# A change to a kernel

A Trainium2 kernel in raw Bass. Each change is traced through the code before it is run; then its result is given, and at the end why.

## The inputs

The reference program's inputs, by name, type and shape:

~~~text
L0_attn_x: float32 [8, 512, 128]
L0_attn_w_q: float32 [128, 1024]
L0_attn_w_kv: float32 [128, 2048]
L0_attn_w_out: float32 [1024, 128]
L0_attn_b_out: float32 [128]
L0_attn_sort_w: float32 [1, 12, 128, 64]
L0_ffn_attn_nw: float32 [128]
L0_ffn_attn_nb: float32 [128]
L0_ffn_wg: float32 [128, 8]
L0_ffn_inter_w: float32 [8, 128, 512]
L0_ffn_inter_b: float32 [8, 512]
L0_ffn_output_w: float32 [8, 512, 128]
L0_ffn_output_b: float32 [8, 128]
L0_ffn_res_inter_w: float32 [128, 512]
L0_ffn_res_inter_b: float32 [512]
L0_ffn_res_output_w: float32 [512, 128]
L0_ffn_res_output_b: float32 [128]
L0_ffn_res_coef: float32 [128, 2]
~~~

## The kernel

This version passes the check below. Parts that the changes do not touch are left out, as marked.

~~~python
from contextlib import ExitStack
import concourse.bass as bass
from concourse import mybir
F32 = mybir.dt.float32
BF16 = mybir.dt.bfloat16
I32 = mybir.dt.int32
ALU = mybir.AluOpType
ACT = mybir.ActivationFunctionType
AX_X = mybir.AxisListType.X
P = 128
TILES = 32
D = 128
DH = 64
HEADS = 16
LOCAL_HEADS = 4
SORT_HEADS = HEADS - LOCAL_HEADS
BUCKETS = 64
W = 8
SEQ = BUCKETS * W
TURNS = 4
TOK = 2 * SEQ
CHUNKS = 4
UNITS = 16
GROUPS = 8
WIN = 10 * W
WIDE = 12 * W
HALF = 32
HALF_WIDE = 9 * W
PAD = W + SEQ + 3 * W
EXPERTS = 8
CAP = 512
INTER = 512
ROW_RB1 = EXPERTS * INTER // P
ROW_NW = ROW_RB1 + INTER // P
ROW_NB = ROW_NW + 1
VEC = ROW_NB + 1
OUT_OF_SEQUENCE = -1.0e30
INVERSE_ROOT_SEED = 0x5F3759DF
PART = TILES // TURNS
ROW = D + 4
BLOCK = PART * ROW
def view(t, part, nparts, offset, dims):
    row = t.shape[1]
    return bass.AP(tensor=t, offset=part * row + offset, ap=[[row, nparts]] + dims)
def layer_norm_stats(nc, link, x, stats, small, n, eps, var_ready, wide=PART, at=0):
    for t in range(n):
        last = nc.vector.bn_stats(stats[:, 6 * t:6 * t + 6], x(t))
    link(last)
    st = stats[:, 0:6 * n].rearrange("p (t s) -> p s t", s=6)
    mean, _, a, b, v = (small[:, i * wide + at:i * wide + at + n] for i in range(5))
    nc.vector.tensor_tensor(a, st[:, 1, :], st[:, 4, :], ALU.add)
    nc.vector.tensor_tensor(b, st[:, 1, :], st[:, 4, :], ALU.subtract)
    link(nc.vector.tensor_tensor(v, st[:, 2, :], st[:, 5, :], ALU.add))
    nc.vector.tensor_scalar(mean, a, 0.5, None, ALU.mult)
    nc.vector.tensor_scalar(v, v, 1.0 / D, eps, ALU.mult, ALU.add)
    link(nc.vector.tensor_tensor(b, b, b, ALU.mult))
    nc.vector.scalar_tensor_tensor(v, b, 0.25, v, ALU.mult, ALU.add).then_inc(var_ready, 1)
def layer_norm_scale(nc, link, small, n, wide=PART):
    _, rstd, a, b, v = (small[:, i * wide:i * wide + n] for i in range(5))
    link(nc.vector.tensor_scalar(a.bitcast(I32), v.bitcast(I32), 1, None, ALU.logical_shift_right))
    link(nc.vector.tensor_scalar(rstd.bitcast(I32), a.bitcast(I32), -1, INVERSE_ROOT_SEED, ALU.mult, ALU.add))
    nc.vector.tensor_scalar(a, v, -0.5, None, ALU.mult)
    for _ in range(3):
        link(nc.vector.tensor_tensor(b, rstd, rstd, ALU.mult))
        link(nc.vector.tensor_tensor(b, b, a, ALU.mult))
        link(nc.vector.scalar_tensor_tensor(rstd, b, 1.5, rstd, ALU.add, ALU.mult))
def layer_norm_rows(nc, small, out, x, n, wide=PART):
    for t in range(n):
        last = nc.vector.tensor_scalar(out(t), x(t), small[:, t:t + 1], small[:, wide + t:wide + t + 1],
                                       ALU.subtract, ALU.mult)
    return last
EMPTIED_BY = {"xt": "act", "at": "act", "gates": "dve", "prefix": "dve", "feats": "act", "v": "act", "k": "act", "rt": "act", "q": "act", "kn": "act", "vr": "act",
              "logits": "dve", "kr": "dve", "out": "dve"}
NEXT_AFTER = {("softmax", 0): [("next norm", "stats")], ("softmax", 8): [("next norm", 0)], ("values", 8): [("next norm", 1)],
              ("softmax", 10): [("next bias",)]}
NORM_AFTER = {("softmax", 1): [("ffn norm", "x1")], ("softmax", 3): [("ffn norm", "scale y")],
# ... lines 77 to 84 left out
    def four(name, c):
        return [(name, c, n) for n in range(4)]
# ... lines 87 to 124 left out
def first_plan():
    four = range(4)
    return ([("v", 0, n) for n in four] + [("feats", g) for g in range(3)] + [("k", 0, n) for n in four] +
            [("logits", 0), ("logits", 1), ("R",)] + [("q", 0, n) for n in four])
class Banks:
    def __init__(self, steps, base, it=None, per_turn=None):
        self.order = [s for s in steps if s[0] in EMPTIED_BY]
        self.base, self.it, self.per_turn = base, it, per_turn
        self.count = {"full": 0, "act": 0, "dve": 0}
        self.nth = {}
        for job in self.order:
            who = EMPTIED_BY[job[0]]
            self.nth[job] = (self.count["full"], self.count[who])
            self.count["full"] += 1
            self.count[who] += 1
    def value(self, which, n):
        v = self.base[which] + n
        return v if self.it is None else self.it * self.per_turn[which] + v
    def total(self):
        return {k: self.base[k] + self.count[k] for k in self.base}
def dispatch_tensors(nc, A):
    if "disp" not in A:
        A["disp"] = nc.dram_tensor("disp", (EXPERTS * CAP + TOK, ROW), F32, kind="Internal").ap()
        A["moe"] = nc.dram_tensor("moe", (TILES * P + EXPERTS * CAP, D), F32, kind="Internal").ap()
        A["at"] = nc.dram_tensor("at", (TURNS, P, TOK), F32, kind="Internal").ap()
    return A["disp"], A["moe"], A["at"]
def residual_weights(x_sb):
    return x_sb[:, 0:INTER], x_sb[:, INTER:INTER + INTER // P * D]
class Gating:
    LINKS = 15
    def __init__(self, nc, ctx, tag, n):
        def sb(name, cols, dt=F32):
            return ctx.enter_context(nc.sbuf_tensor(f"{name}_{tag}", [P, cols], dt))
        E = EXPERTS
# ... lines 159 to 169 left out
    def bcast(self, col, k):
        return col.unsqueeze(2).to_broadcast([P, self.n, k])
    def make_constants(self, link):
        g, E, n = self.nc.gpsimd, EXPERTS, self.n
        g.memset(self.upper[:, :], 1.0)
        g.memset(self.ones[:, :], 1.0)
        g.memset(self.chosen_bf[:, :], 0.0)
        g.iota(self.slot_i[:, :], pattern=[[P, n]], base=E * CAP, channel_multiplier=1)
        g.iota(self.counts_i[:, 0:E], pattern=[[-1, E]], base=E, channel_multiplier=0)
        link(g.iota(self.counts_i[:, E:2 * E], pattern=[[CAP, E]], base=0, channel_multiplier=0))
        link(g.affine_select(out=self.upper[:, :], in_=self.upper[:, :], compare_op=ALU.is_gt, fill=0.0, base=0,
                             pattern=[[1, P]], channel_multiplier=-1))
        g.tensor_copy(self.spare[:, :], self.slot_i[:, :])
        g.tensor_copy(self.rank[:, :], self.counts_i[:, 0:E])
        g.tensor_copy(self.first_slot[:, :], self.counts_i[:, E:2 * E])
    def shift(self, link, logits):
        v, E, n = self.nc.vector, EXPERTS, self.n
        lg = logits[:, 0:n * (E + 2)].rearrange("p (t e) -> p t e", e=E + 2)
        v.tensor_reduce(self.gmax, lg[:, :, 0:E], AX_X, ALU.max)
        link(v.tensor_reduce(self.cmax, lg[:, :, E:E + 2], AX_X, ALU.max))
        v.tensor_tensor(self.gt[:, :, 0:E], lg[:, :, 0:E], self.bcast(self.gmax, E), ALU.subtract)
        return v.tensor_tensor(self.gt[:, :, E:E + 2], lg[:, :, E:E + 2], self.bcast(self.cmax, 2), ALU.subtract)
    def choose(self, link, live):
        v, E, n, gt = self.nc.vector, EXPERTS, self.n, self.gt
        rank = view(self.rank, 0, P, 0, [[0, n], [1, E]])
        w1 = self.work1[:, :].rearrange("p (t e) -> p t e", e=E)
        w2 = self.work2[:, :].rearrange("p (t e) -> p t e", e=E)
# ... lines 197 to 209 left out
    def prefix(self, bank):
        t, E, n = self.nc.tensor, EXPERTS, self.n
        t.matmul(bank[:, 0:(n + 1) * E], self.upper[:, :], self.chosen_bf[:, :], start=True, stop=False)
        for k in range(1, n + 1):
            last = t.matmul(bank[:, k * E:(n + 1) * E], self.ones[:, :], self.chosen_bf[:, 0:(n + 1 - k) * E],
                            start=False, stop=(k == n))
        return last
    def locate(self, link, bank, carry):
        v, E, n = self.nc.vector, EXPERTS, self.n
        w2 = self.work2[:, :].rearrange("p (t e) -> p t e", e=E)
        link(v.tensor_tensor(w2, bank[:, 0:n * E].rearrange("p (t e) -> p t e", e=E),
                             carry.unsqueeze(1).to_broadcast([P, n, E]), ALU.add))
        return v.tensor_tensor(carry, carry, bank[:, n * E:(n + 1) * E], ALU.add)
    def slots(self, link, share_out, c0_out):
        v, E, n, gt = self.nc.vector, EXPERTS, self.n, self.gt
        w1 = self.work1[:, :].rearrange("p (t e) -> p t e", e=E)
        w2 = self.work2[:, :].rearrange("p (t e) -> p t e", e=E)
# ... lines 227 to 238 left out
def attention_block(nc, ctx, x_sb, ident, vecs, w_gate, base_dram, A):
    def sb(name, cols, dt=F32):
        return ctx.enter_context(nc.sbuf_tensor(name, [P, cols], dt))
    def psum(name, cols):
        return ctx.enter_context(nc.psum_tensor(name, [P, cols], F32))
    def sem(name):
        return ctx.enter_context(nc.semaphore(name))
# ... lines 246 to 259 left out
    KEYS = 2 * TOK + 64
# ... lines 261 to 278 left out
    bn = sb("bn", 6 * PART)
    ln_small = sb("ln_small", 10 * PART)
# ... lines 281 to 283 left out
    G = Gating(nc, ctx, "a", PART)
# ... lines 285 to 288 left out
    WORK_BANKS = 3
# ... lines 290 to 292 left out
    ps_o = psum("ps_o", 512)
# ... lines 294 to 299 left out
    consts_ready = sem("consts_ready")
# ... lines 301 to 304 left out
    base_ready = sem("base_ready")
    rows_ready = sem("rows_ready")
# ... lines 307 to 318 left out
    var_ready = sem("var_ready")
# ... lines 320 to 348 left out
    o_full = sem("o_full")
    o_done = sem("o_done")
    xg = x_sb[:, :].rearrange("p (t r) -> p t r", r=ROW)[:, PART:, 0:D]
    WIDE_LN = 2 * PART
    yr = y_rows[:, :].rearrange("p (t r) -> p t r", r=ROW)
    def x_tiles(block, t, n):
        cols = x_sb[:, bass.ds(block * BLOCK + t * ROW, n * ROW)]
        return cols.rearrange("p (t r) -> p t r", r=ROW)[:, :, 0:D]
    FIRST, TURN, LAST = first_plan(), plan(range(CHUNKS), True), plan(range(CHUNKS), False)
# ... lines 358 to 360 left out
    def first_banks():
        return Banks(FIRST, before_first)
    def turn_banks(it):
        return Banks(TURN, before_turns, it, per_turn)
    def last_banks():
        return Banks(LAST, {k: before_turns[k] + (TURNS - 1) * per_turn[k] for k in per_turn})
    def own_keys(c, pp, cols):
        return view(keys, 0, P, (2 * KEYS if c % 2 else 0) + pp * TOK, cols)
    def own_first(c):
        return c % 2 == 0
    def mixed_keys(pp, cols):
        return view(keys, 0, P, KEYS + pp * TOK, cols)
    def spread(u):
        if u < 4:
            shape, src, m, n = (GROUPS, 4, 24), [[24, GROUPS], [0, 4], [1, 24]], (mask_loc, [[0, GROUPS], [24, 4], [1, 24]]), WIDE
        else:
            a = 2 * GROUPS
            shape, src, m, n = (a, W, W), [[W, a], [0, W], [1, W]], (mask_sort, [[0, a], [W, W], [1, W]]), P
        return nc.vector.tensor_tensor(p_wide[:, 0:GROUPS * n].rearrange("p (a m b) -> p a m b", m=shape[1], b=shape[2]),
                                       view(probs, 0, P, 0, src), view(m[0], 0, P, 0, m[1]), ALU.mult)
    def full(eng, banks, job):
        eng.wait_ge(work_full, banks.value("full", banks.nth[job][0] + 1))
    def emptied(eng, banks, job):
        who = EMPTIED_BY[job[0]]
        eng.wait_ge(work_act if who == "act" else work_dve, banks.value(who, banks.nth[job][1] + 1))
    def bank(banks, job):
        o = banks.nth[job][0] % WORK_BANKS * 512
        return work[:, o:o + 512]
# ... lines 389 to 392 left out
        def load_x(i):
            sp.dma_start(xg[:, PART * i:PART * (i + 1), :], xd[:, PART * i:PART * (i + 1), :]).then_inc(x_loaded[i], 16)
# ... lines 395 to 411 left out
        def local_values(banks):
            emptied(sp, banks, ("v", 0, 3))
            for b in range(2):
                for g in range(GROUPS):
                    lo = 1 if g == 0 else 0
                    hi = 9 if g == GROUPS - 1 else 10
                    src = BUCKETS * b + GROUPS * g - 1
                    sp.dma_start(view(vals[0], lo * W, (hi - lo) * W, (b * GROUPS + g) * 256, [[1, 256]]),
                                 view(v_nat, src + lo, hi - lo, 0, [[256, W], [1, 256]])).then_inc(loc_loaded, 16)
# ... lines 421 to 449 left out
        w1, w2 = residual_weights(x_sb)
# ... lines 451 to 461 left out
        def link(ins):
            done[0] += 1
            ins.then_inc(pool_chain, 1)
            pool.wait_ge(pool_chain, done[0])
# ... lines 466 to 505 left out
        def add_bias(block):
            xv = x_tiles(block, 0, PART)
            nc.gpsimd.tensor_tensor(xv, xv, view(bias_out, 0, P, 0, [[0, PART], [1, D]]), ALU.add).then_inc(x_biased, 1)
# ... lines 509 to 539 left out
        def transposed(n):
            act.wait_ge(xt_full, n + 1)
            src = work[:, n * 512:n * 512 + 512]
            nc.scalar.copy(xn_cur[:, n * 512:n * 512 + 512], src)
            nc.scalar.copy(view(xn_turned, 0, P, 64 * n, [[P, W], [1, 64]]), src.rearrange("p (u t) -> p t u", t=W)).then_inc(xt_done, 1)
        def turn(it, steps, banks):
            def empty(job, dst, src):
                full(act, banks, job)
                nc.scalar.copy(dst, src).then_inc(work_act, 1)
# ... lines 549 to 635 left out
    def _(dve):
        done = [0]
        def link(ins):
            done[0] += 1
            ins.then_inc(dve_chain, 1)
            dve.wait_ge(dve_chain, done[0])
        def normalise_first():
            dve.wait_ge(x_loaded[0], 16)
            layer_norm_stats(nc, link, lambda t: xg[:, t, :], bn, ln_small, PART, 1e-5, var_ready, WIDE_LN)
            dve.wait_ge(var_ready, 1)
            layer_norm_scale(nc, link, ln_small, PART, WIDE_LN)
            for half in range(2):
                t0 = 4 * half
                layer_norm_rows(nc, ln_small[:, 4 * half:], lambda t: xn_nat[:, (t0 + t) * D:(t0 + t + 1) * D],
                                lambda t: xg[:, t0 + t, :], 4, WIDE_LN).then_inc(xn_ready, 1)
            dve.wait_ge(xn_ready, 2)
        def bucket_sums():
            nc.vector.tensor_reduce(xsum_cur[:, :], xn_cur[:, :].rearrange("p (b w) -> p b w", w=W), AX_X,
                                    ALU.add).then_inc(xsum_ready, 1)
        def turn(it, steps, banks):
            rmax, rsum, rinv = (rstat[:, 16 * k:16 * k + SORT_HEADS] for k in range(3))
            hs = [(0, 8), (8, 12)]
            R_LINKS = 4
            NORM_LINKS = 2 * (3 + 11) + 3
            def rlink(k, ins):
                ins.then_inc(r_link, 1)
                dve.wait_ge(r_link, it * R_LINKS + (R_LINKS + k + 1))
# ... lines 663 to 683 left out
            def shifted_scores(u):
# ... lines 685 to 701 left out
                dve.wait_ge(s_done, it * UNITS + (u + 1))
                nc.vector.tensor_reduce(dst, src, AX_X, ALU.add).then_inc(picked, 1)
                dve.wait_ge(picked, it * UNITS + (u + 1))
                if u < 4:
                    nc.vector.tensor_tensor(sv, sv, edge[:, :], ALU.add).then_inc(edge_done, 1)
                    dve.wait_ge(edge_done, it * 4 + (u + 1))
                nc.vector.tensor_reduce(stat[:, 0:GROUPS], sv3, AX_X, ALU.max).then_inc(max_done, 1)
# ... lines 709 to 711 left out
            def probabilities(u):
                k = 24 if u < 4 else 16
                sv3 = shifted[:, 0:GROUPS * k].rearrange("p (g k) -> p g k", k=k)
                dve.wait_ge(exped, it * UNITS + (u + 1))
                nc.vector.tensor_reduce(stat[:, GROUPS:2 * GROUPS], sv3, AX_X, ALU.add).then_inc(sum_done, 1)
                dve.wait_ge(sum_done, it * UNITS + (u + 1))
                nc.vector.reciprocal(stat[:, 2 * GROUPS:3 * GROUPS], stat[:, GROUPS:2 * GROUPS]).then_inc(inv_done, 1)
# ... lines 719 to 726 left out
            def norm_link(ins):
                norm_links[0] += 1
                ins.then_inc(norm_chain, 1)
                dve.wait_ge(norm_chain, it * NORM_LINKS + norm_links[0])
            def ffn_norm(part):
                def x(t):
                    return x_sb[:, bass.ds(it * BLOCK + t * ROW, D)]
                def y(t):
                    return yr[:, t, 0:D]
# ... lines 736 to 740 left out
                elif part == "y":
                    dve.wait_ge(rows_free, it + 1)
                    layer_norm_rows(nc, ln_small, y, x, PART, WIDE_LN).then_inc(y_ready, 1)
                elif part == "of y":
                    dve.wait_ge(y_ready, it + 1)
# ... lines 746 to 749 left out
                else:
                    dve.wait_ge(base_ready, it + 1)
                    layer_norm_rows(nc, ln_small, y, y, PART, WIDE_LN).then_inc(rows_ready, 1)
            def next_norm(part):
                def x(t):
                    return x_sb[:, bass.ds((it + 2) * BLOCK + t * ROW, D)]
                if part == "stats":
                    layer_norm_stats(nc, norm_link, x, bn, ln_small, PART, 1e-5, next_var, WIDE_LN, PART)
                    dve.wait_ge(next_var, it + 1)
                else:
                    layer_norm_rows(nc, ln_small[:, PART + 4 * part:], lambda t: xn_nat[:, (4 * part + t) * D:(4 * part + t + 1) * D],
                                    lambda t: x(4 * part + t), 4, WIDE_LN).then_inc(xn_ready, 1)
            gate_links = [0]
            def gate_link(ins):
                gate_links[0] += 1
                ins.then_inc(gate_chain, 1)
                dve.wait_ge(gate_chain, it * Gating.LINKS + gate_links[0])
# ... lines 767 to 780 left out
            for step in steps:
# ... lines 782 to 804 left out
                elif step[0] == "out":
# ... lines 806 to 810 left out
                    nc.vector.tensor_tensor(xs, xs, bank(banks, step).rearrange("p (t d) -> p t d", d=D),
                                            ALU.add).then_inc(work_dve, 1)
        normalise_first()
        dve.wait_ge(xt_done, 2)
        bucket_sums()
        dve.wait_ge(consts_ready, 1)
        turn(-1, FIRST, first_banks())
        dve.wait_ge(consts_ready, 2)
        for i in range(1, TURNS):
            dve.wait_ge(x_loaded[i], 16)
# ... lines 821 to 824 left out
    def _(pe):
        def transposed(n):
            pe.wait_ge(xn_ready, n + 1)
            for t in range(4):
                T = 4 * n + t
                last = nc.tensor.transpose(work[:, T * P:T * P + P], xn_nat[:, T * D:T * D + D], ident[:, :])
            last.then_inc(xt_full, 1)
        def turn(it, steps, banks):
            def free_bank(job):
                n = banks.nth[job][0]
                if n >= WORK_BANKS:
                    emptied(pe, banks, banks.order[n - WORK_BANKS])
                elif n == 0 and steps is not FIRST:
                    pe.wait_ge(work_act, banks.value("act", 0))
                    pe.wait_ge(work_dve, banks.value("dve", 0))
                return bank(banks, job)
# ... lines 841 to 863 left out
            def to_keys(u):
                pe.wait_ge(p_spread, it * UNITS + (u + 1))
                if u:
                    pe.wait_ge(e_done, it * UNITS + u)
                n = WIDE if u < 4 else P
                for g in range(GROUPS):
                    last = nc.tensor.transpose(ps_e[0:n, g * P:g * P + P], p_wide[:, g * n:g * n + n], ident[:, :])
                last.then_inc(e_full, 1)
            def values(u):
# ... lines 873 to 879 left out
                if u:
                    pe.wait_ge(o_done, it * UNITS + u)
                n = P if c else WIN
                for g in range(GROUPS):
                    for j in range(2):
                        o = (b * GROUPS + g) * 256 + (2 * pp + j) * 64
                        p = p_t[u % 2][0:n, g * P:(g + 1) * P].rearrange("k (h j q) -> k j h q", h=2, j=2)
                        last = nc.tensor.matmul(ps_o[64 * j:64 * j + 64, g * 64:g * 64 + 64], vals[c % 2][0:n, o:o + 64],
                                                p[:, j], start=True, stop=True)
                last.then_inc(o_full, 1)
            for step in steps:
                kind = step[0]
# ... lines 892 to 908 left out
                elif kind == "at":
                    n = step[1]
                    if n == 0:
                        pe.wait_ge(rows_ready, it + 1)
                    w = free_bank(step)
                    for t in range(4):
# ... lines 915 to 926 left out
                elif kind == "xt":
# ... lines 928 to 930 left out
                    for t in range(4):
                        T = 4 * n + t
# ... lines 933 to 1000 left out
                elif kind == "out":
                    c, n = step[1:]
                    if n == 0:
                        pe.wait_ge(o_done, it * UNITS + (4 * c + 4))
                    w = free_bank(step)
                    for t in range(4):
# ... lines 1007 to 1019 left out
        pe.wait_ge(ffn_loaded, 96)
        pe.wait_ge(consts_ready, 2)
        with pe.Fori(0, TURNS - 1) as it:
            turn(it, TURN, turn_banks(it))
        turn(TURNS - 1, LAST, last_banks())
def feed_forward_block(nc, ctx, x_sb, ident, vecs, w_gate, base_dram, A, out):
    def sb(name, cols, dt=F32):
        return ctx.enter_context(nc.sbuf_tensor(name, [P, cols], dt))
    def psum(name, cols):
        return ctx.enter_context(nc.psum_tensor(name, [P, cols], F32))
    def sem(name):
        return ctx.enter_context(nc.semaphore(name))
    E = EXPERTS
    CH = INTER // P
    GRP = TILES // 4
    KNOWN = GRP - 2
    H_BANKS = CH
    PIECES = 8
    moe_sb = sb("moe_sb", TILES * D)
    y_rows = sb("y_rows_b", BLOCK)
    a_t = sb("a_t", TILES * P)
    res_w1, res_w2 = residual_weights(x_sb)
    w1 = [sb(f"w1_{i}", INTER) for i in range(2)]
    w2 = [sb(f"w2_{i}", CH * D) for i in range(2)]
    b2 = sb("b2", E * D)
    res_b2 = sb("res_b2", D)
    cols = sb("cols", VEC)
    bn = sb("bn_b", 6 * PART)
    ln_small = sb("ln_small_b", 5 * PART)
    c0 = sb("c0", TILES)
    sending = sb("sending", 1)
    G = Gating(nc, ctx, "b", PART)
    carry = x_sb[:, TOK:TOK + E]
    h_t = [sb(f"h_t{i}", CH * 512) for i in range(2)]
# ... lines 1054 to 1056 left out
    xe_t = [sb(f"xe_t{i}", CAP) for i in range(2)]
    eo = [sb(f"eo{i}", 512) for i in range(2)]
    disp, moe, at_dram = dispatch_tensors(nc, A)
    ps_t = psum("ps_t", 1024)
    ps_h = psum("ps_h", H_BANKS * 512)
    ps_o = psum("ps_o_b", 1024)
    ps_g, ps_l = ps_t[:, 0:512], ps_t[:, 512:1024]
    mlp_in = sem("mlp_in")
    b2_in = sem("b2_in")
    at_in = [sem(f"at_in{i}") for i in range(TURNS)]
    consts_ready = sem("consts_ready_b")
    eo_ready = sem("eo_ready")
    eo_link = sem("eo_link")
    pool_chain = sem("pool_chain_b")
    dve_chain = sem("dve_chain_b")
    var_ready = sem("var_ready_b")
    base_ready = sem("base_ready_b")
    ids_ready = sem("ids_ready_b")
    rows_ready = sem("rows_ready_b")
# ... lines 1076 to 1086 left out
    h_full = sem("h_full")
    h_done = sem("h_done")
    o_full = sem("o_full_b")
    o_done = sem("o_done_b")
# ... lines 1091 to 1095 left out
    xt_full = sem("xt_full_b")
    xt_done = sem("xt_done_b")
    sent = [sem(f"sent{i}") for i in range(2)]
    res_added = sem("res_added")
    moe_in = [sem(f"moe_in{i}") for i in range(PIECES)]
    fin = sem("fin")
    stored = sem("stored")
    rg = x_sb[:, :].rearrange("p (t r) -> p t r", r=ROW)[:, PART:, :]
    x1g = rg[:, TILES - PART:, 0:D]
    yr = y_rows[:, :].rearrange("p (t r) -> p t r", r=ROW)
    mg = moe_sb[:, :].rearrange("p (t d) -> p t d", d=D)
    c_b1, c_rb1, c_nw, c_nb = 0, ROW_RB1, ROW_NW, ROW_NB
    GELU = ACT.Gelu_apprx_tanh
    block = ctx.enter_context(nc.Block())
    @block.sync
    def _(sp):
        sp.dma_start(a_t[:, 0:512], at_dram[1, :, 0:512]).then_inc(at_in[0], 16)
        sp.dma_start(a_t[:, 512:TOK], at_dram[1, :, 512:TOK]).then_inc(at_in[1], 16)
        sp.dma_start(res_b2[:, :], A["res_output_b"].rearrange("(a d) -> a d", a=1).to_broadcast([P, D])).then_inc(mlp_in, 16)
        for i in range(1, TURNS - 1):
            sp.dma_start(a_t[:, i * TOK:(i + 1) * TOK], at_dram[i + 1]).then_inc(at_in[i + 1], 16)
        sp.dma_start(b2[:, :], A["output_b"].rearrange("(a e) d -> a (e d)", a=1).to_broadcast([P, E * D])).then_inc(b2_in, 16)
        def load_w1(e, i):
            sp.dma_start(w1[i][:, :], A["inter_w"][bass.ds(e, 1), :, :].rearrange("a p n -> (a p) n")).then_inc(w1_loaded[i], 16)
        def load_w2(e, i):
            sp.dma_start(w2[i][:, :].rearrange("p (c d) -> p c d", d=D),
                         A["output_w"][bass.ds(e, 1), :, :].rearrange("a (c p) d -> p (a c) d", p=P)).then_inc(w2_loaded[i], 16)
        for i in range(2):
            load_w1(i, i)
            load_w2(i, i)
        sp.wait_ge(scattered, 16 * PART)
        for e in range(E):
            sp.dma_start(xe_all[:, e * CAP // P * ROW:(e + 1) * CAP // P * ROW],
                         disp[e * CAP:(e + 1) * CAP, :].rearrange("(p j) r -> p (j r)", p=P)).then_inc(xe_loaded[e], 16)
        with sp.Fori(0, E // 2 - 1) as turn:
            for i in range(2):
                sp.wait_ge(h_full, turn * (2 * CH) + (GRP * CH + CH * (i + 1)))
                load_w1(turn * 2 + (2 + i), i)
                sp.wait_ge(o_full, turn * 4 + (2 * GRP + 2 + 2 * i))
                load_w2(turn * 2 + (2 + i), i)
        for i in range(2):
            sp.wait_ge(sent[i], 64 * (E // 2))
        t = TILES // PIECES
        for i in range(PIECES):
            sp.dma_start(mg[:, t * i:t * i + t, :],
                         moe[0:TILES * P, :].rearrange("(p t) d -> p t d", t=TILES)[:, t * i:t * i + t, :]).then_inc(moe_in[i], 16)
        for i in range(PIECES):
            sp.wait_ge(fin, i + 1)
            sp.dma_start(out.rearrange("b (t p) d -> p (b t) d", p=P)[:, t * i:t * i + t, :],
                         rg[:, t * i:t * i + t, 0:D]).then_inc(stored, 16)
        sp.wait_ge(stored, 16 * PIECES)
    @block.gpsimd
    def _(pool):
        done = [0]
        def link(ins):
            done[0] += 1
            ins.then_inc(pool_chain, 1)
            pool.wait_ge(pool_chain, done[0])
        nc.gpsimd.tensor_copy(yr[:, :, D:ROW].bitcast(I32), rg[:, TILES - PART:, D:ROW].bitcast(I32)).then_inc(ids_ready, 1)
        G.make_constants(link)
        nc.gpsimd.memset(sending[:, :], 0.0).then_inc(consts_ready, 1)
        pool.wait_ge(ids_ready, 1)
        pool.wait_ge(rows_ready, 1)
        pool.wait_ge(slots_ready, 1)
        for t in range(PART):
            nc.gpsimd.indirect_dma_start(out=disp[:, :], out_offset=bass.IndirectOffsetOnAxis(ap=G.slot_i[:, t:t + 1], axis=0),
                                         in_=yr[:, t, :], in_offset=None).then_inc(scattered, 16)
        for e in range(E):
            i = e % 2
            for j in range(4):
                if j % 2 == 0:
                    pool.wait_ge(eo_ready, 2 * e + j // 2 + 1)
                nc.gpsimd.indirect_dma_start(
                    out=moe[:, :],
                    out_offset=bass.IndirectOffsetOnAxis(ap=view(xe_all, 0, P, (4 * e + j) * ROW + D, [[1, 1]]).bitcast(I32), axis=0),
                    in_=eo[i][:, j * D:j * D + D], in_offset=None).then_inc(sent[i], 16)
    def gelu_steps(act, base, i, bias, chunks=range(CH)):
        for c in chunks:
            act.wait_ge(h_full, base + (c + 1))
            nc.scalar.activation(h_t[i][:, c * 512:c * 512 + 512], ps_h[:, c * 512:c * 512 + 512], GELU,
                                 bias=bias(c)).then_inc(h_done, 1)
    @block.scalar
    def _(act):
        act.sem_inc(h_done, H_BANKS)
        def res_gelu(g):
            gelu_steps(act, g * CH, g % 2, lambda c: cols[:, c_rb1 + c:c_rb1 + c + 1])
        act.wait_ge(vecs_full, 1)
        nc.scalar.copy(cols[:, :], ps_l[:, 0:VEC]).then_inc(vecs_done, 1)
        act.wait_ge(vecs_done, 1)
        res_gelu(0)
        res_gelu(1)
        res_gelu(2)
        for n in range(2):
            act.wait_ge(t_full, n + 1)
            g = KNOWN + n
            nc.scalar.activation(a_t[:, g * 512:g * 512 + 512], ps_t[:, n * 512:n * 512 + 512], ACT.Identity,
                                 scale=cols[:, c_nw:c_nw + 1], bias=cols[:, c_nb:c_nb + 1]).then_inc(t_done, 1)
        res_gelu(3)
        act.wait_ge(shift_ready, 1)
        nc.scalar.activation(G.gates[:, :], G.gates[:, :], ACT.Exp).then_inc(exp_ready, 1)
        for g in range(4, GRP):
            res_gelu(g)
        with act.Fori(0, E // 2) as turn:
            for i in range(2):
                act.wait_ge(xt_full, turn * 2 + (i + 1))
                nc.scalar.activation(xe_t[i][:, :], ps_t[:, i * 512:i * 512 + 512], ACT.Identity,
                                     scale=cols[:, c_nw:c_nw + 1], bias=cols[:, c_nb:c_nb + 1]).then_inc(xt_done, 1)
                gelu_steps(act, turn * (2 * CH) + (GRP * CH + CH * i), i,
                           lambda c: cols[:, bass.ds(turn * (2 * CH) + (i * CH + c), 1)])
    @block.vector
    def _(dve):
        done = [0]
        def link(ins):
            done[0] += 1
            ins.then_inc(dve_chain, 1)
            dve.wait_ge(dve_chain, done[0])
        dve.sem_inc(o_done, 1)
        def add_residual(g):
            i = g % 2
            rv = res[i][:, :].rearrange("p (t d) -> p t d", d=D)
            dve.wait_ge(o_full, 2 * g + 2)
            nc.vector.tensor_tensor(rv.rearrange("p (a t) d -> p a t d", a=2), view(ps_o, 0, P, 0, [[512, 2], [D, 2], [1, D]]),
                                    view(res_b2, 0, P, 0, [[0, 2], [0, 2], [1, D]]), ALU.add).then_inc(o_done, 1)
            dve.wait_ge(o_done, g + 2)
            nc.vector.tensor_tensor(rv, rv, c0[:, 4 * g:4 * g + 4].unsqueeze(2).to_broadcast([P, 4, D]),
                                    ALU.mult).then_inc(res_link, 1)
            dve.wait_ge(res_link, g + 1)
            xs = rg[:, 4 * g:4 * g + 4, 0:D]
            nc.vector.tensor_tensor(xs, xs, rv, ALU.add).then_inc(res_added, 1)
        def y(t):
            return yr[:, t, 0:D]
        layer_norm_stats(nc, link, lambda t: x1g[:, t, :], bn, ln_small, PART, 1e-5, var_ready)
        nc.vector.tensor_copy(c0[:, 0:TILES - PART], rg[:, 0:TILES - PART, D + 2])
        dve.wait_ge(var_ready, 1)
        layer_norm_scale(nc, link, ln_small, PART)
        link(layer_norm_rows(nc, ln_small, y, lambda t: x1g[:, t, :], PART))
        layer_norm_stats(nc, link, y, bn, ln_small, PART, 1e-12, var_ready)
        nc.vector.tensor_tensor(x1g, x1g, yr[:, :, 0:D], ALU.add).then_inc(base_ready, 1)
        dve.wait_ge(var_ready, 2)
        layer_norm_scale(nc, link, ln_small, PART)
        dve.wait_ge(base_ready, 1)
        layer_norm_rows(nc, ln_small, y, y, PART).then_inc(rows_ready, 1)
        dve.wait_ge(mlp_in, 16)
        dve.wait_ge(consts_ready, 1)
        dve.wait_ge(ids_ready, 1)
        add_residual(0)
        add_residual(1)
        add_residual(2)
        dve.wait_ge(g_full, 1)
        G.shift(link, ps_g).then_inc(shift_ready, 1)
        dve.wait_ge(exp_ready, 1)
        G.choose(link, 1.0).then_inc(chosen_ready, 1)
        dve.wait_ge(l_full, 1)
        link(G.locate(link, ps_l, carry))
        G.slots(link, yr[:, :, D + 1], c0[:, TILES - PART:]).then_inc(slots_ready, 1)
        def stage(e, i):
            src = xe_all[:, bass.ds(e * (CAP // P * ROW), CAP // P * ROW)].rearrange("p (j r) -> p j r", r=ROW)
            nc.vector.tensor_copy(xe[i][:, :].rearrange("p (j d) -> p j d", d=D), src[:, :, 0:D]).then_inc(xe_ready, 1)
        def finish_rows(turn, i):
            be = b2[:, bass.ds(turn * (2 * D) + i * D, D)].unsqueeze(1).to_broadcast([P, 2, D])
            cols_e = xe_all[:, bass.ds(turn * (2 * CAP // P * ROW) + i * (CAP // P * ROW), CAP // P * ROW)]
            for half in range(2):
                ev = eo[i][:, half * 256:half * 256 + 256].rearrange("p (t d) -> p t d", d=D)
                dve.wait_ge(o_full, turn * 4 + (2 * GRP + 2 * i + half + 1))
                ins = nc.vector.tensor_tensor(ev, ps_o[:, half * 512:half * 512 + 256].rearrange("p (t d) -> p t d", d=D), be, ALU.add)
                if half:
                    ins.then_inc(o_done, 1)
                    dve.wait_ge(o_done, turn * 2 + (GRP + i + 2))
                else:
                    ins.then_inc(eo_link, 1)
                    dve.wait_ge(eo_link, turn * 2 + (i + 1))
                share = cols_e.rearrange("p (j r) -> p j r", r=ROW)[:, 2 * half:2 * half + 2, D + 1:D + 2].to_broadcast([P, 2, D])
                nc.vector.tensor_tensor(ev, ev, share, ALU.mult).then_inc(eo_ready, 1)
        for g in range(3, GRP - 2):
            add_residual(g)
        for i in range(2):
            dve.wait_ge(xe_loaded[i], 16)
            stage(i, i)
            add_residual(GRP - 2 + i)
        for e in range(2, E):
            dve.wait_ge(xe_loaded[e], 16)
        def stage_after_next(turn, i):
            dve.wait_ge(xt_full, turn * 2 + (i + 1))
            stage(turn * 2 + (2 + i), i)
# ... lines 1280 to 1288 left out
        for i in range(2):
            dve.wait_ge(sent[i], 64 * (E // 2 - 1))
            finish_rows(E // 2 - 1, i)
        dve.wait_ge(res_added, GRP)
        t = TILES // PIECES
        for i in range(PIECES):
            dve.wait_ge(moe_in[i], 16)
            part = rg[:, t * i:t * i + t, 0:D]
            nc.vector.tensor_tensor(part, part, mg[:, t * i:t * i + t, :], ALU.add).then_inc(fin, 1)
    @block.tensor
    def _(pe):
        nc.tensor.transpose(ps_l[:, 0:VEC], vecs[0:VEC, :], ident[0:VEC, 0:VEC]).then_inc(vecs_full, 1)
        def inner(base, wa, moving):
            for c in range(CH):
                pe.wait_ge(h_done, base + (c + 1))
                nc.tensor.matmul(ps_h[:, c * 512:c * 512 + 512], wa[:, c * P:c * P + P], moving,
                                 start=True, stop=True).then_inc(h_full, 1)
        def outer(base, passes, i, wb):
            pe.wait_ge(h_done, base + (H_BANKS + CH))
            pe.wait_ge(o_done, passes + 1)
            for j in range(4):
                for c in range(CH):
                    o = j // 2 * 512 + j % 2 * D
                    last = nc.tensor.matmul(ps_o[:, o:o + D],
                                            h_t[i][:, c * 512 + j * P:c * 512 + j * P + P],
                                            wb[:, c * D:c * D + D], start=(c == 0), stop=(c == CH - 1))
                if j % 2:
                    last.then_inc(o_full, 1)
        def res_inner(g):
            if g < 2:
                pe.wait_ge(at_in[g], 16)
            elif g < KNOWN and g % 2 == 0:
                pe.wait_ge(at_in[g // 2 + 1], 16)
            if g == KNOWN:
                pe.wait_ge(t_done, 2)
            inner(g * CH, res_w1, a_t[:, g * 512:g * 512 + 512])
        def res_outer(g):
            outer(g * CH, g, g % 2, res_w2)
        def expert_inner(turn, i):
            pe.wait_ge(w1_loaded[i], turn * 16 + 16)
            pe.wait_ge(xt_done, turn * 2 + (i + 1))
            inner(turn * (2 * CH) + (GRP * CH + CH * i), w1[i], xe_t[i][:, :])
        def expert_columns(turn, i):
            pe.wait_ge(xe_ready, turn * 2 + (i + 1))
            for j in range(4):
                last = nc.tensor.transpose(ps_t[:, i * 512 + j * P:i * 512 + j * P + P], xe[i][:, j * D:j * D + D],
                                           ident[:, :])
            last.then_inc(xt_full, 1)
        def expert_outer(turn, i):
            pe.wait_ge(w2_loaded[i], turn * 16 + 16)
            outer(turn * (2 * CH) + (GRP * CH + CH * i), turn * 2 + (GRP + i), i, w2[i])
        res_inner(0)
        res_inner(1)
        res_outer(0)
        res_inner(2)
        res_outer(1)
        pe.wait_ge(rows_ready, 1)
        pe.wait_ge(vecs_done, 1)
        for n in range(2):
            for t in range(4):
                last = nc.tensor.transpose(ps_t[:, n * 512 + t * P:n * 512 + t * P + P], yr[:, 4 * n + t, 0:D], ident[:, :])
            last.then_inc(t_full, 1)
        res_outer(2)
        pe.wait_ge(t_done, 2)
        for t in range(PART):
            T = TILES - PART + t
            last = nc.tensor.matmul(ps_g[:, t * (E + 2):(t + 1) * (E + 2)], a_t[:, T * P:T * P + P], w_gate[:, :],
                                    start=True, stop=True)
        last.then_inc(g_full, 1)
        res_inner(3)
        res_inner(4)
        res_outer(3)
        pe.wait_ge(chosen_ready, 1)
        G.prefix(ps_l).then_inc(l_full, 1)
        for g in range(5, GRP):
            res_inner(g)
            res_outer(g - 1)
        expert_columns(0, 0)
        res_outer(GRP - 1)
        expert_inner(0, 0)
        expert_columns(0, 1)
        with pe.Fori(0, E // 2 - 1) as turn:
# ... lines 1371 to 1377 left out
        expert_inner(last_turn, 1)
        expert_outer(last_turn, 0)
        expert_outer(last_turn, 1)
_INS = ['x', 'w_q', 'w_kv', 'w_out', 'b_out', 'sort_w']
_FFN = ['attn_nw', 'attn_nb', 'wg', 'inter_w', 'inter_b', 'output_w', 'output_b', 'res_inter_w', 'res_inter_b',
        'res_output_w', 'res_output_b', 'res_coef']
def program(nc, A, out):
    with ExitStack() as outer:
        x_sb = outer.enter_context(nc.sbuf_tensor("x_sb", [P, (TURNS + 1) * BLOCK], F32))
        ident = outer.enter_context(nc.sbuf_tensor("ident", [P, P], F32))
        vecs = outer.enter_context(nc.sbuf_tensor("vecs", [P, D], F32))
        w_gate = outer.enter_context(nc.sbuf_tensor("w_gate", [P, EXPERTS + 2], F32))
        base_dram = nc.dram_tensor("base", (TURNS, P, PART * D), F32, kind="Internal").ap()
        with ExitStack() as ctx:
            attention_block(nc, ctx, x_sb, ident, vecs, w_gate, base_dram, A)
        with ExitStack() as ctx:
            feed_forward_block(nc, ctx, x_sb, ident, vecs, w_gate, base_dram, A, out)
def kernel(**inputs):
# ... lines 1396 to 1401 left out
    for prefix, names in (("L0_attn_", _INS), ("L0_ffn_", _FFN)):
        for name in names:
            a = _np.ascontiguousarray(inputs[prefix + name])
            arrays[f"in_{name}_dram"] = a
            args[name] = nc.dram_tensor(f"in_{name}_dram", a.shape, _mybir.dt.from_np(a.dtype), kind="ExternalInput").ap()
    out = nc.dram_tensor("out_0_dram", (8, SEQ, D), _mybir.dt.float32, kind="ExternalOutput").ap()
# ... lines 1408 to 1411 left out
~~~

## The check

Each version is built for the chip and then run in the instruction-level simulator with its race detector on. The run must end, and the outputs must be finite and agree with the reference within bounds. A version can fail by a data race, a semaphore race, a deadlock, NaN or inf, wrong values, a read of memory that it has not written, or a refusal by the build. The simulator fills memory that was never written with NaN and refuses most reads of bytes that still belong to an earlier tile. The race detector takes semaphore waits and drains, with what follows from them, as order. Queue order serves between TensorE's matmuls and transposes, except in the row-tile case below; on another engine it does not order a compute instruction's write after an earlier compute instruction's read, whatever the distance. It also counts as data races, when nothing orders them, two engines on one PSUM bank and 32-partition quadrant, reads included; two matmuls from different row tiles of one tiling mode into one bank and quadrant; and two Pool instructions in which different Q7 cores both read or both write the same 16 partitions, the cores being counted from each operand's start partition. A wait on an engine's compute instruction covers its earlier compute instructions. Most reads of SBUF or PSUM bytes last written under another tensor's name are refused, padding included.

## Change 1, to the kernel above

~~~diff
--- before.py
+++ after.py
@@ -1032,8 +1032,10 @@
     E = EXPERTS
     CH = INTER // P
     GRP = TILES // 4
+    AHEAD = 6
     KNOWN = GRP - 2
     H_BANKS = CH
+    O_BANKS = 2
     PIECES = 8
     moe_sb = sb("moe_sb", TILES * D)
     y_rows = sb("y_rows_b", BLOCK)
@@ -1047,7 +1049,6 @@
     bn = sb("bn_b", 6 * PART)
     ln_small = sb("ln_small_b", 5 * PART)
     c0 = sb("c0", TILES)
-    sending = sb("sending", 1)
     G = Gating(nc, ctx, "b", PART)
     carry = x_sb[:, TOK:TOK + E]
     h_t = [sb(f"h_t{i}", CH * 512) for i in range(2)]
@@ -1059,14 +1060,13 @@
     disp, moe, at_dram = dispatch_tensors(nc, A)
     ps_t = psum("ps_t", 1024)
     ps_h = psum("ps_h", H_BANKS * 512)
-    ps_o = psum("ps_o_b", 1024)
+    ps_o = psum("ps_o_b", O_BANKS * 512)
     ps_g, ps_l = ps_t[:, 0:512], ps_t[:, 512:1024]
     mlp_in = sem("mlp_in")
     b2_in = sem("b2_in")
     at_in = [sem(f"at_in{i}") for i in range(TURNS)]
     consts_ready = sem("consts_ready_b")
     eo_ready = sem("eo_ready")
-    eo_link = sem("eo_link")
     pool_chain = sem("pool_chain_b")
     dve_chain = sem("dve_chain_b")
     var_ready = sem("var_ready_b")
@@ -1096,8 +1096,9 @@
     xt_full = sem("xt_full_b")
     xt_done = sem("xt_done_b")
     sent = [sem(f"sent{i}") for i in range(2)]
+    moe_in = [sem(f"moe_in{i}") for i in range(PIECES)]
+    eo_link = sem("eo_link")
     res_added = sem("res_added")
-    moe_in = [sem(f"moe_in{i}") for i in range(PIECES)]
     fin = sem("fin")
     stored = sem("stored")
     rg = x_sb[:, :].rearrange("p (t r) -> p t r", r=ROW)[:, PART:, :]
@@ -1129,9 +1130,9 @@
                          disp[e * CAP:(e + 1) * CAP, :].rearrange("(p j) r -> p (j r)", p=P)).then_inc(xe_loaded[e], 16)
         with sp.Fori(0, E // 2 - 1) as turn:
             for i in range(2):
-                sp.wait_ge(h_full, turn * (2 * CH) + (GRP * CH + CH * (i + 1)))
+                sp.wait_ge(h_full, turn * (2 * CH) + (AHEAD * CH + CH * (i + 1)))
                 load_w1(turn * 2 + (2 + i), i)
-                sp.wait_ge(o_full, turn * 4 + (2 * GRP + 2 + 2 * i))
+                sp.wait_ge(o_full, turn * 4 + (2 * AHEAD + 2 + 2 * i))
                 load_w2(turn * 2 + (2 + i), i)
         for i in range(2):
             sp.wait_ge(sent[i], 64 * (E // 2))
@@ -1153,7 +1154,7 @@
             pool.wait_ge(pool_chain, done[0])
         nc.gpsimd.tensor_copy(yr[:, :, D:ROW].bitcast(I32), rg[:, TILES - PART:, D:ROW].bitcast(I32)).then_inc(ids_ready, 1)
         G.make_constants(link)
-        nc.gpsimd.memset(sending[:, :], 0.0).then_inc(consts_ready, 1)
+        nc.gpsimd.memset(moe_sb[:, TILES * D - 1:TILES * D], 0.0).then_inc(consts_ready, 1)
         pool.wait_ge(ids_ready, 1)
         pool.wait_ge(rows_ready, 1)
         pool.wait_ge(slots_ready, 1)
@@ -1177,31 +1178,34 @@
     @block.scalar
     def _(act):
         act.sem_inc(h_done, H_BANKS)
-        def res_gelu(g):
-            gelu_steps(act, g * CH, g % 2, lambda c: cols[:, c_rb1 + c:c_rb1 + c + 1])
+        def res_gelu(g, after=0, chunks=range(CH)):
+            gelu_steps(act, (after + g) * CH, g % 2, lambda c: cols[:, c_rb1 + c:c_rb1 + c + 1], chunks)
         act.wait_ge(vecs_full, 1)
         nc.scalar.copy(cols[:, :], ps_l[:, 0:VEC]).then_inc(vecs_done, 1)
         act.wait_ge(vecs_done, 1)
         res_gelu(0)
         res_gelu(1)
-        res_gelu(2)
+        res_gelu(2, chunks=range(2))
         for n in range(2):
             act.wait_ge(t_full, n + 1)
             g = KNOWN + n
             nc.scalar.activation(a_t[:, g * 512:g * 512 + 512], ps_t[:, n * 512:n * 512 + 512], ACT.Identity,
                                  scale=cols[:, c_nw:c_nw + 1], bias=cols[:, c_nb:c_nb + 1]).then_inc(t_done, 1)
-        res_gelu(3)
+        res_gelu(2, chunks=range(2, CH))
         act.wait_ge(shift_ready, 1)
         nc.scalar.activation(G.gates[:, :], G.gates[:, :], ACT.Exp).then_inc(exp_ready, 1)
-        for g in range(4, GRP):
+        res_gelu(3)
+        for g in range(4, AHEAD):
             res_gelu(g)
         with act.Fori(0, E // 2) as turn:
             for i in range(2):
                 act.wait_ge(xt_full, turn * 2 + (i + 1))
                 nc.scalar.activation(xe_t[i][:, :], ps_t[:, i * 512:i * 512 + 512], ACT.Identity,
                                      scale=cols[:, c_nw:c_nw + 1], bias=cols[:, c_nb:c_nb + 1]).then_inc(xt_done, 1)
-                gelu_steps(act, turn * (2 * CH) + (GRP * CH + CH * i), i,
+                gelu_steps(act, turn * (2 * CH) + (AHEAD * CH + CH * i), i,
                            lambda c: cols[:, bass.ds(turn * (2 * CH) + (i * CH + c), 1)])
+        for g in range(AHEAD, GRP):
+            res_gelu(g, E)
     @block.vector
     def _(dve):
         done = [0]
@@ -1209,14 +1213,15 @@
             done[0] += 1
             ins.then_inc(dve_chain, 1)
             dve.wait_ge(dve_chain, done[0])
-        dve.sem_inc(o_done, 1)
-        def add_residual(g):
+        dve.sem_inc(o_done, O_BANKS)
+        def add_residual(g, after=0):
             i = g % 2
+            n = after + g
             rv = res[i][:, :].rearrange("p (t d) -> p t d", d=D)
-            dve.wait_ge(o_full, 2 * g + 2)
-            nc.vector.tensor_tensor(rv.rearrange("p (a t) d -> p a t d", a=2), view(ps_o, 0, P, 0, [[512, 2], [D, 2], [1, D]]),
-                                    view(res_b2, 0, P, 0, [[0, 2], [0, 2], [1, D]]), ALU.add).then_inc(o_done, 1)
-            dve.wait_ge(o_done, g + 2)
+            dve.wait_ge(o_full, 2 * n + 2)
+            nc.vector.tensor_tensor(rv, ps_o[:, i * 512:i * 512 + 512].rearrange("p (t d) -> p t d", d=D),
+                                    view(res_b2, 0, P, 0, [[0, 4], [1, D]]), ALU.add).then_inc(o_done, 1)
+            dve.wait_ge(o_done, O_BANKS + n + 1)
             nc.vector.tensor_tensor(rv, rv, c0[:, 4 * g:4 * g + 4].unsqueeze(2).to_broadcast([P, 4, D]),
                                     ALU.mult).then_inc(res_link, 1)
             dve.wait_ge(res_link, g + 1)
@@ -1224,23 +1229,22 @@
             nc.vector.tensor_tensor(xs, xs, rv, ALU.add).then_inc(res_added, 1)
         def y(t):
             return yr[:, t, 0:D]
+        def first_y(t):
+            return moe_sb[:, t * D:t * D + D]
         layer_norm_stats(nc, link, lambda t: x1g[:, t, :], bn, ln_small, PART, 1e-5, var_ready)
         nc.vector.tensor_copy(c0[:, 0:TILES - PART], rg[:, 0:TILES - PART, D + 2])
         dve.wait_ge(var_ready, 1)
         layer_norm_scale(nc, link, ln_small, PART)
-        link(layer_norm_rows(nc, ln_small, y, lambda t: x1g[:, t, :], PART))
-        layer_norm_stats(nc, link, y, bn, ln_small, PART, 1e-12, var_ready)
-        nc.vector.tensor_tensor(x1g, x1g, yr[:, :, 0:D], ALU.add).then_inc(base_ready, 1)
+        link(layer_norm_rows(nc, ln_small, first_y, lambda t: x1g[:, t, :], PART))
+        layer_norm_stats(nc, link, first_y, bn, ln_small, PART, 1e-12, var_ready)
         dve.wait_ge(var_ready, 2)
         layer_norm_scale(nc, link, ln_small, PART)
-        dve.wait_ge(base_ready, 1)
-        layer_norm_rows(nc, ln_small, y, y, PART).then_inc(rows_ready, 1)
+        layer_norm_rows(nc, ln_small, y, first_y, PART).then_inc(rows_ready, 1)
+        nc.vector.tensor_tensor(x1g, x1g, mg[:, 0:PART, :], ALU.add).then_inc(base_ready, 1)
         dve.wait_ge(mlp_in, 16)
         dve.wait_ge(consts_ready, 1)
         dve.wait_ge(ids_ready, 1)
         add_residual(0)
-        add_residual(1)
-        add_residual(2)
         dve.wait_ge(g_full, 1)
         G.shift(link, ps_g).then_inc(shift_ready, 1)
         dve.wait_ge(exp_ready, 1)
@@ -1256,22 +1260,22 @@
             cols_e = xe_all[:, bass.ds(turn * (2 * CAP // P * ROW) + i * (CAP // P * ROW), CAP // P * ROW)]
             for half in range(2):
                 ev = eo[i][:, half * 256:half * 256 + 256].rearrange("p (t d) -> p t d", d=D)
-                dve.wait_ge(o_full, turn * 4 + (2 * GRP + 2 * i + half + 1))
+                dve.wait_ge(o_full, turn * 4 + (2 * AHEAD + 2 * i + half + 1))
                 ins = nc.vector.tensor_tensor(ev, ps_o[:, half * 512:half * 512 + 256].rearrange("p (t d) -> p t d", d=D), be, ALU.add)
                 if half:
                     ins.then_inc(o_done, 1)
-                    dve.wait_ge(o_done, turn * 2 + (GRP + i + 2))
+                    dve.wait_ge(o_done, turn * 2 + (O_BANKS + AHEAD + i + 1))
                 else:
                     ins.then_inc(eo_link, 1)
                     dve.wait_ge(eo_link, turn * 2 + (i + 1))
                 share = cols_e.rearrange("p (j r) -> p j r", r=ROW)[:, 2 * half:2 * half + 2, D + 1:D + 2].to_broadcast([P, 2, D])
                 nc.vector.tensor_tensor(ev, ev, share, ALU.mult).then_inc(eo_ready, 1)
-        for g in range(3, GRP - 2):
+        for g in range(1, AHEAD - 2):
             add_residual(g)
         for i in range(2):
             dve.wait_ge(xe_loaded[i], 16)
             stage(i, i)
-            add_residual(GRP - 2 + i)
+            add_residual(AHEAD - 2 + i)
         for e in range(2, E):
             dve.wait_ge(xe_loaded[e], 16)
         def stage_after_next(turn, i):
@@ -1289,6 +1293,8 @@
         for i in range(2):
             dve.wait_ge(sent[i], 64 * (E // 2 - 1))
             finish_rows(E // 2 - 1, i)
+        for g in range(AHEAD, GRP):
+            add_residual(g, E)
         dve.wait_ge(res_added, GRP)
         t = TILES // PIECES
         for i in range(PIECES):
@@ -1298,36 +1304,35 @@
     @block.tensor
     def _(pe):
         nc.tensor.transpose(ps_l[:, 0:VEC], vecs[0:VEC, :], ident[0:VEC, 0:VEC]).then_inc(vecs_full, 1)
-        def inner(base, wa, moving):
-            for c in range(CH):
+        def inner(base, wa, moving, chunks=range(CH)):
+            for c in chunks:
                 pe.wait_ge(h_done, base + (c + 1))
                 nc.tensor.matmul(ps_h[:, c * 512:c * 512 + 512], wa[:, c * P:c * P + P], moving,
                                  start=True, stop=True).then_inc(h_full, 1)
-        def outer(base, passes, i, wb):
+        def outer(base, emptied, i, wb, columns):
             pe.wait_ge(h_done, base + (H_BANKS + CH))
-            pe.wait_ge(o_done, passes + 1)
+            pe.wait_ge(o_done, emptied + O_BANKS)
             for j in range(4):
                 for c in range(CH):
-                    o = j // 2 * 512 + j % 2 * D
-                    last = nc.tensor.matmul(ps_o[:, o:o + D],
+                    last = nc.tensor.matmul(ps_o[:, columns(j):columns(j) + D],
                                             h_t[i][:, c * 512 + j * P:c * 512 + j * P + P],
                                             wb[:, c * D:c * D + D], start=(c == 0), stop=(c == CH - 1))
                 if j % 2:
                     last.then_inc(o_full, 1)
-        def res_inner(g):
+        def res_inner(g, after=0, chunks=range(CH)):
             if g < 2:
                 pe.wait_ge(at_in[g], 16)
             elif g < KNOWN and g % 2 == 0:
                 pe.wait_ge(at_in[g // 2 + 1], 16)
             if g == KNOWN:
                 pe.wait_ge(t_done, 2)
-            inner(g * CH, res_w1, a_t[:, g * 512:g * 512 + 512])
-        def res_outer(g):
-            outer(g * CH, g, g % 2, res_w2)
+            inner((after + g) * CH, res_w1, a_t[:, g * 512:g * 512 + 512], chunks)
+        def res_outer(g, after=0):
+            outer((after + g) * CH, AHEAD + E if after else g - 1, g % 2, res_w2, lambda j: g % 2 * 512 + j * D)
         def expert_inner(turn, i):
             pe.wait_ge(w1_loaded[i], turn * 16 + 16)
             pe.wait_ge(xt_done, turn * 2 + (i + 1))
-            inner(turn * (2 * CH) + (GRP * CH + CH * i), w1[i], xe_t[i][:, :])
+            inner(turn * (2 * CH) + (AHEAD * CH + CH * i), w1[i], xe_t[i][:, :])
         def expert_columns(turn, i):
             pe.wait_ge(xe_ready, turn * 2 + (i + 1))
             for j in range(4):
@@ -1336,35 +1341,35 @@
             last.then_inc(xt_full, 1)
         def expert_outer(turn, i):
             pe.wait_ge(w2_loaded[i], turn * 16 + 16)
-            outer(turn * (2 * CH) + (GRP * CH + CH * i), turn * 2 + (GRP + i), i, w2[i])
+            outer(turn * (2 * CH) + (AHEAD * CH + CH * i), turn * 2 + (AHEAD + i), i, w2[i], lambda j: j // 2 * 512 + j % 2 * D)
         res_inner(0)
         res_inner(1)
         res_outer(0)
-        res_inner(2)
-        res_outer(1)
+        res_inner(2, chunks=range(2))
         pe.wait_ge(rows_ready, 1)
         pe.wait_ge(vecs_done, 1)
         for n in range(2):
             for t in range(4):
                 last = nc.tensor.transpose(ps_t[:, n * 512 + t * P:n * 512 + t * P + P], yr[:, 4 * n + t, 0:D], ident[:, :])
             last.then_inc(t_full, 1)
-        res_outer(2)
+        res_inner(2, chunks=range(2, CH))
         pe.wait_ge(t_done, 2)
         for t in range(PART):
             T = TILES - PART + t
             last = nc.tensor.matmul(ps_g[:, t * (E + 2):(t + 1) * (E + 2)], a_t[:, T * P:T * P + P], w_gate[:, :],
                                     start=True, stop=True)
         last.then_inc(g_full, 1)
-        res_inner(3)
-        res_inner(4)
-        res_outer(3)
+        res_outer(1)
+        res_inner(3, chunks=range(2))
         pe.wait_ge(chosen_ready, 1)
         G.prefix(ps_l).then_inc(l_full, 1)
-        for g in range(5, GRP):
+        res_inner(3, chunks=range(2, CH))
+        res_outer(2)
+        for g in range(4, AHEAD):
             res_inner(g)
             res_outer(g - 1)
         expert_columns(0, 0)
-        res_outer(GRP - 1)
+        res_outer(AHEAD - 1)
         expert_inner(0, 0)
         expert_columns(0, 1)
         with pe.Fori(0, E // 2 - 1) as turn:
@@ -1378,6 +1383,10 @@
         expert_inner(last_turn, 1)
         expert_outer(last_turn, 0)
         expert_outer(last_turn, 1)
+        res_inner(AHEAD, E)
+        res_inner(AHEAD + 1, E)
+        res_outer(AHEAD, E)
+        res_outer(AHEAD + 1, E)
 _INS = ['x', 'w_q', 'w_kv', 'w_out', 'b_out', 'sort_w']
 _FFN = ['attn_nw', 'attn_nb', 'wg', 'inter_w', 'inter_b', 'output_w', 'output_b', 'res_inter_w', 'res_inter_b',
         'res_output_w', 'res_output_b', 'res_coef']
~~~

### Trace

1. Hunks in diff order.
 - Constants AHEAD = 6 and O_BANKS = 2.
 - `sending` goes. `ps_o_b` keeps 1024 columns. `eo_link` and `moe_in` are declared in another place.
 - SP: the weight reload thresholds on `h_full` and `o_full` use AHEAD.
 - Pool: the marker memset goes to the last column of `moe_sb`.
 - ACT: gelu of group 2 is split in two, `res_gelu(3)` follows the exp, and groups 6 and 7 follow the experts.
 - DVE: `o_done` is seeded with 2, residual passes read one bank `i*512`, the first norm writes `moe_sb`, and the base add comes after `rows_ready`.
 - DVE: residuals are renumbered; groups 6 and 7 come last.
 - PE: chunk ranges, one-bank residual passes, new order, tail of groups 6 and 7.

2. SP thresholds. Turn 0, i=0: `h_full` >= 24+4 = 28, which is the residual groups 0..5 (24) plus expert 0's four chunks. `o_full` >= 14 is 12 from six passes plus expert 0's two. Turn 2, i=1: 16+24+8 = 48, so expert 5 is done with `w1[1]`, and `load_w1(7, 1)` follows. The counts agree.

3. `moe_sb`: who writes before the reads? `link(layer_norm_rows(nc, ln_small, first_y, ...))` writes columns 0..1023 under that name, and the link waits before `bn_stats` reads them. Pool writes only column 4095, so nothing overlaps. The later `moe_in` DMAs overwrite both: SP first waits `sent[i]` for 256, whose DMAs follow `eo_ready` from DVE. DVE had waited `consts_ready` (the memset) and had issued the reads of `moe_sb` earlier, and a wait on an engine's compute instruction covers its earlier compute instructions. Ordered. The end of the attention block, which held these bytes before, is partly left out.

4. Base add and the removed `base_ready` wait. The wait previously separated the reads of `yr` by the add from the in-place write of `yr`. Now `layer_norm_rows(nc, ln_small, y, first_y, PART)` reads `moe_sb` and writes `yr`, and `x1g += mg[:, 0:PART, :]` also only reads `moe_sb`. There is no conflict. Shapes are [128, 8, 128] on both sides. Earlier reads of `x1g` by the first norm are behind its link. The next touch of `x1g` is `add_residual(6)`, many DVE waits later; the first `o_done` wait already covers the add. `ln_small` and `bn` are rewritten only after the link and the `var_ready` waits.

5. `h_done` and `h_full` order. PE: 0, 1, 2(0,1), 2(2,3), 3(0,1), 3(2,3), 4, 5, experts as groups 6..13, then `res_inner(6, E)` at base 56 and 7 at base 60. ACT: 0, 1, 2(0,1), 2(2,3), 3, 4, 5, experts at base 24.., then 56 and 60. The same sequence. Chunk N needs `h_done` >= N+1 with a seed of 4, hence gelu N-4 done: the same `ps_h` bank emptied. First trip 0 needs 1; chunk 12 needs 13, so nine gelus; chunk 63 needs 64, so sixty.

6. Can the split lock ACT and PE together? PE issues 2(0,1) after needing gelus 5 and 6, then waits `rows_ready` and `vecs_done`, and transposes. ACT runs gelu 2(0,1), then takes `t_full`. PE's 2(2,3) needs gelus 7 and 8, which exist. Then PE waits `t_done` 2 and sends `g_full`. ACT's 2(2,3) needs `h_full` 12, already issued, and then it waits `shift_ready`. DVE gets there after `add_residual(0)`, needing `o_full` 2 from `res_outer(0)`, which precedes on PE. PE's outer 1 needs `h_done` 12, eight gelus, done. Inner 3(0,1) needs gelus 9 and 10, done before the exp. `chosen_ready` needs exp only. PE's 3(2,3) needs gelus 11 and 12, before the exp too. No cycle.

7. `ps_o` and `o_done`. Residual g waits `o_done` >= g-1+2 = g+1. With seed 2 that is g-1 passes emptied, that is 0..g-2, and bank g%2 was last used by g-2. Values: g=0 wants 1, g=2 wants 3, g=5 wants 6. DVE's bank read waits `o_full` >= 2g+2 while PE writes the other bank. Expert pass 6+k wants 8+k: all earlier passes emptied, as it uses both banks. In `finish_rows` half 0 reads bank 0 after `o_full` 13 while PE fills bank 1. Its own wait on `o_done` is 9+k, matching the increment. Expert 7: k=7, outer wants 15 and DVE waits 16. Tail: both outers want 14+2 = 16, so all of 0..13 are emptied; g=6 uses bank 0, g=7 bank 1. `add_residual(6, 8)` waits `o_full` 30 and `o_done` 17, the next 32 and 18. All exact.

8. Does `h_t` get overwritten early? Gelu waits only `h_full`, but that PE matmul lies after the outer of two groups back: inner 3 after outer 1, inner 4 after outer 2, inner 5 after outer 3, expert inner 6 after outer 4, inner 14 after outer 12. PE queue order plus that semaphore closes it. The PE loop body is left out and unchanged.

9. Middle progress. DVE after `slots`: residuals 1, 2, 3. Outer 3 wants `o_done` 4 (residual 1), outer 4 wants 5. `stage(0)` follows residual 3, which needs `o_full` 8 from outer 3; PE's `expert_columns(0, 0)` waits `xe_ready` 1 after outer 4. `stage(1)` follows residual 4, needing `o_full` 10, and PE has issued outer 4 by then. Outer 5 wants 6, residual 3. Scatter needs `slots_ready`, already sent. It moves on. `res_link` runs g+1 in the order 0..5, 6, 7, as it is incremented.

10. `ps_t` banks. The `vecs` copy is behind `vecs_done`; transposes into both banks are read by ACT behind `t_done` 2. Gate results lie in bank 0 and prefix in bank 1, after `chosen_ready`. `expert_columns(0, 0)` overwrites bank 0 after `xe_ready`, later than DVE's shift; `expert_columns(0, 1)` overwrites bank 1 after locate. No meeting.

11. `res[i]` on DVE: is the write after the earlier read ordered? `add_residual(g-1)` waits `o_done` on an instruction later than the read by `res_added` of g-2, so the wait covers it. For g=6 and 7 the expert waits lie between too. The lines that allocate `res` and `xe` are left out.

12. Late inputs of groups 6 and 7. `a_t` columns 3072..4095 come from ACT, `t_done` 2 is waited again at g == KNOWN, and `a_t` has no later writer. `res_w1` and `res_w2` in `x_sb[:, 0:1024]` and `carry` at 1024..1031 are apart, and `rg` starts at 1056. `c0[:, 24:32]` comes from `slots`, earlier on DVE.

13. New operands. DVE reads `ps_o` as [128, 4, 128] within one bank, with one PSUM input and `res_b2` as a zero-step view in SBUF; the Trainium skill allows one PSUM tensor input per VectorE instruction. Residual outputs are 128 fp32 columns at `g%2*512 + j*128`, inside a bank. `start` at c=0 clears the bank's bits, but each j's accumulation closes before the next opens; the skill says bits, not data, are cleared, so finished columns survive.

14. Moved declarations keep the same number of semaphores. What a slot number means to the builder is not shown.

15. Forecast: no fault was found. The riskiest new access is the tail residual passes in banks the last expert filled, closed by `pe.wait_ge(o_done, emptied + O_BANKS)` at 16. Unseen loop bodies and the unseen attention tail leave some doubt.

Verdict before the run: it passes the check (chance of passing: 86 in 100).

### Result

The version passed the check. It also gave the right result on a Trainium2 chip.

## Why change 1 passed

A near version failed with a data race:

~~~text
RaceCondition: Single-core race (core 0)
WRITE(moe_sb) without proper synchronization with prior op WRITE(moe_sb) which is Pool instruction #130, but this WRITE is only synchronized with Pool instructions through #118.
Prior Instruction I-5665 :  PL Memset out=[dt.float32@moe_sb_set:[[4096, 128], [1, 1]]] mode=Const constant=0  update:S[consts_ready_b]++1
[cut]
~~~

From that version to this one:

~~~diff
--- before.py
+++ after.py
@@ -1155,5 +1155,5 @@
         nc.gpsimd.tensor_copy(yr[:, :, D:ROW].bitcast(I32), rg[:, TILES - PART:, D:ROW].bitcast(I32)).then_inc(ids_ready, 1)
         G.make_constants(link)
-        nc.gpsimd.memset(moe_sb[:, 0:1], 0.0).then_inc(consts_ready, 1)
+        nc.gpsimd.memset(moe_sb[:, TILES * D - 1:TILES * D], 0.0).then_inc(consts_ready, 1)
         pool.wait_ge(ids_ready, 1)
         pool.wait_ge(rows_ready, 1)
~~~

The easiest break is the new double use of `moe_sb`. DVE's first norm writes `first_y(t)`, eight tiles of 128, columns 0 to 1023, before `dve.wait_ge(consts_ready, 1)`. Pool's marker memset, which raises that semaphore, therefore has no order against those writes, and only disjoint bytes keep the two apart. The line `nc.gpsimd.memset(moe_sb[:, TILES * D - 1:TILES * D], 0.0)` puts the marker in column 4095.

The near version put it at `moe_sb[:, 0:1]`, inside `first_y(0)`. Its message names that memset, Pool instruction #130, and says the later write of `moe_sb` was ordered with Pool only through #118. The later instruction is cut off; it is likely DVE's `layer_norm_rows` write of tile 0. The rule, from the message: a write that overlaps another engine's write needs a wait covering it.

Column 4095 is written again by the last `moe_in` DMA. That is ordered: DVE waits `consts_ready`, later raises `eo_ready`, Pool then sends, and SP waits `sent[i]` for 256 before loading. The same chain covers DVE's reads of columns 0 to 1023. In the kernel before change 1 the marker had its own tensor, `sending`, so no such overlap could arise.

The trace in hindsight. The forecast was right. Step 3 decided it: DVE writes columns 0..1023, Pool "only column 4095", and the `consts_ready`, `eo_ready`, `sent` chain orders the reload. Step 15 named the tail residual passes as riskiest; its wait at 16 is correct, though the near run broke at step 3's place.

Steps 3, 8 and 11 touched left-out lines (attention tail, PE loop body, allocation of `res` and `xe`), and step 14 left the semaphore numbering open. The pass settles those doubts for this version in the simulator; the given chip result was also right.

To carry over. When a small marker write moves from its own tensor into a shared buffer, compare its exact columns with every write and read made before the wait on that marker. Then find the wait chain that orders it before any later write of the same bytes.
